# A change to a kernel

A Trainium2 kernel in Tile. Each change is traced through the code before it is run; then its result is given, and at the end why.

## The inputs

The reference program's inputs, by name, type and shape:

~~~text
L0_attn_x: float32 [8, 512, 256]
L0_attn_w_gate: float32 [256, 4]
L0_attn_w_q: float32 [256, 128]
L0_attn_w_k: float32 [4, 256, 128]
L0_attn_w_v: float32 [4, 256, 256]
L0_attn_w_gk1: float32 [4, 256, 16]
L0_attn_w_gk2: float32 [4, 16, 128]
L0_attn_b_gk: float32 [4, 128]
L0_attn_w_ks: float32 [256, 128]
L0_attn_w_vs: float32 [256, 256]
L0_attn_w_gk1s: float32 [256, 16]
L0_attn_w_gk2s: float32 [16, 128]
L0_attn_b_gks: float32 [128]
L0_attn_w_g: float32 [256, 256]
L0_attn_w_o: float32 [256, 256]
L0_attn_norm_w: float32 [64]
L0_ffn_Ws: float32 [256, 8]
L0_ffn_bs: float32 [8]
L0_ffn_W1: float32 [8, 256, 1024]
L0_ffn_b1: float32 [8, 1024]
L0_ffn_W2: float32 [8, 1024, 256]
L0_ffn_b2: float32 [8, 256]
~~~

## The kernel

This version passes the check below. Parts that the changes do not touch are left out, as marked.

~~~python
from contextlib import ExitStack
import concourse.bass as bass
import concourse.tile as tile
from concourse import mybir
from concourse._compat import with_exitstack
F32 = mybir.dt.float32
I32 = mybir.dt.int32
AF = mybir.ActivationFunctionType
ALU = mybir.AluOpType
AX = mybir.AxisListType
P = 128
B, S, D = 8, 512, 256
NC = S // P
# ... lines 14 to 16 left out
H, HK, HV = 4, 32, 64
DK, DV = H * HK, H * HV
# ... lines 19 to 26 left out
CH = 64
# ... lines 28 to 34 left out
E, F = 8, 1024
# ... lines 36 to 38 left out
ROW = D + E
# ... lines 40 to 143 left out
):
# ... lines 145 to 151 left out
        psum["mm"] = way_ctx.enter_context(tc.tile_pool(name=f"mm{way}", bufs=n_mm, space=PSUM))
        psum["acc"] = way_ctx.enter_context(tc.tile_pool(name=f"acc{way}", bufs=2, space=PSUM))
    def bank(name):
        return psum["mm"].tile([P, 512], F32, tag="mm", name=name)
    def aux(name):
        return psum["mm"].tile([P, 512], F32, tag="aux", bufs=2, name=name)
# ... lines 158 to 160 left out
        return psum["mm"].tile([P, 2, 512], F32, tag="pair", bufs=1, name=name)
# ... lines 162 to 169 left out
    ident, ones = C("ident"), C("ones")
# ... lines 171 to 247 left out
    def gate_and_logits(bp, sp, up, b, xnT):
        gate = bp.tile([P, NC, DV], F32, tag="gate", name=f"gate_{b}")
# ... lines 250 to 263 left out
            ls = up.tile([P, NC // 2 * DV], F32, tag="sq", name=f"ls_{b}_{i}")
# ... lines 265 to 319 left out
    def head_norms(sp, up, b, halves):
        ms = sp.tile([P, NC, H], F32, tag="ms", name=f"ms_{b}")
        for i in range(NC // 2):
            sq = up.tile([P, 2, DV], F32, tag="sq", name=f"sq_{b}_{i}")
# ... lines 324 to 331 left out
    def projected_out(up, b, xt, halves, gate, ri):
        for i in range(NC // 2):
            og = up.tile([P, 2, DV], F32, tag="og", name=f"og_{b}_{i}")
# ... lines 335 to 362 left out
    def expert_inputs(bp, sp, b, xt):
        xr = bp.tile([P, NC, ROW], F32, tag="xn", name=f"xr_{b}")
        layernorm(sp, xt, xr, f"f{b}")
        xrT = bp.tile([P, 2, S], F32, tag="xrT", bufs=1, name=f"xrT_{b}")
        transposed(xrT, xr, f"f{b}")
        rp = aux(f"rp_{b}")
# ... lines 369 to 377 left out
        re = sp.tile([P, NC, E], F32, tag="re", name=f"re_{b}")
# ... lines 379 to 384 left out
        rm = sp.tile([P, NC], F32, tag="rm", name=f"rm_{b}")
# ... lines 386 to 394 left out
    def finish(bp, sp, up, b, xt, halves, gate):
        ri = head_norms(sp, up, b, halves)
        projected_out(up, b, xt, halves, gate, ri)
        expert_inputs(bp, sp, b, xt)
    NG = 1 + M // 2
    far = cpool.tile([P, B * NG * NCH], F32, name="far")
    squares = cpool.tile([P, 2 * NS + 1], F32, name="squares")
    def attention_by_chunks():
        with ExitStack() as actx:
            wc = actx.enter_context(tc.tile_pool(name="wc", bufs=1))
            bp = actx.enter_context(tc.tile_pool(name="bp", bufs=2))
            sp = actx.enter_context(tc.tile_pool(name="sp", bufs=2))
            up = actx.enter_context(tc.tile_pool(name="up", bufs=2))
            xp = actx.enter_context(tc.tile_pool(name="xp", bufs=4))
            state = [{} for _ in range(B)]
# ... lines 410 to 413 left out
            at = wc.tile([P, NCH // 2, H, CH], F32, name="at")
# ... lines 415 to 429 left out
            def low_rank(m):
                tp = bank(f"w1t_{m}")
                for k in range(2):
                    nc.tensor.transpose(tp[:LOW, k * P : (k + 1) * P], wgk1[:, k, m, :], ident)
# ... lines 434 to 449 left out
            def turned(dst, src, name, pair=True):
                n = src.shape[1]
                both = two_banks(f"tp_{name}") if pair else None
                for k in range(2):
                    tp = both[:, k, :] if pair else aux(f"tp_{name}_{k}")
                    for c in range(n):
                        nc.tensor.transpose(tp[:, c * P : (c + 1) * P], src[:, c, k * P : (k + 1) * P], ident)
                    if not pair:
                        nc.scalar.copy(dst[:, k, :], tp[:, : n * P])
                if pair:
                    nc.scalar.copy(dst, both[:, :, : n * P])
            def a_moments(b):
                state[b]["of_a"] = moments(sp, state[b]["x"], f"a{b}")
            def a_rows(b):
                q = state[b]
                q["xn"] = bp.tile([P, NC, D], F32, tag="xn", name=f"xn_{b}")
                normalised(q["x"], q["xn"], *q["of_a"])
                q["xrows"] = dpool.tile([1 + S, D], F32, name=f"xrows_{b}")
                nc.sync.dma_start(out=q["xrows"][0:1, :], in_=zero)
                nc.sync.dma_start(out=q["xrows"][1:, :].rearrange("(c p) d -> p c d", p=P), in_=q["xn"])
                q["yrows"] = dpool.tile([1 + M * CAP, DV], F32, name=f"yrows_{b}")
                nc.sync.dma_start(out=q["yrows"][0:1, :], in_=zero)
            def a_turned(b, pair=True):
                q = state[b]
                q["xT"] = bp.tile([P, 2, S], F32, tag="xT", bufs=4, name=f"xnT_{b}")
                turned(q["xT"], q["xn"], f"a{b}", pair)
            def gate_products(b):
                q = state[b]
                q["gate"] = bp.tile([P, NC, DV + M], F32, tag="gate", bufs=3, name=f"gate_{b}")
                for c in range(NC):
                    gp = aux(f"gp_{b}_{c}")
                    for k in range(2):
                        nc.tensor.matmul(
                            gp[:, : DV + M],
# ... lines 484 to 488 left out
                    nc.scalar.copy(q["gate"][:, c, :], gp[:, : DV + M])
            def silu_log(b, i):
                q = state[b]
                ls = q["ls", i] = up.tile([P, NC // 2, DV], F32, tag="sq", name=f"ls_{b}_{i}")
                nc.scalar.activation(ls, q["gate"][:, 2 * i : 2 * i + 2, :DV], AF.Abs)
                nc.scalar.activation(ls, ls, AF.Exp, scale=-1.0)
                nc.scalar.activation(ls, ls, AF.Ln, bias=1.0)
            def silu_sum(b, i):
                q = state[b]
                ls = q["ls", i]
                nc.vector.scalar_tensor_tensor(ls, q["gate"][:, 2 * i : 2 * i + 2, :DV], 0.0, ls, ALU.min, ALU.subtract)
            def silu_exp(b, i):
                nc.scalar.activation(state[b]["ls", i], state[b]["ls", i], AF.Exp)
            def silu(b, i):
                q = state[b]
                gf = q["gate"][:, 2 * i : 2 * i + 2, :DV]
                nc.vector.tensor_tensor(gf, gf, q["ls", i], ALU.mult)
            def chosen(b):
                q = state[b]
                lg_in = q["gate"][:, :, DV:]
                mx = sp.tile([P, NC], F32, tag="mx", name=f"mx_{b}")
                nc.vector.tensor_reduce(mx, lg_in, AX.X, ALU.max)
# ... lines 511 to 527 left out
                nc.vector.tensor_reduce(sel, ahead, AX.X, ALU.add)
# ... lines 529 to 533 left out
            def counted(b):
                q = state[b]
# ... lines 536 to 544 left out
            def placed(b):
                q = state[b]
# ... lines 547 to 572 left out
            def who_product(b):
                q = state[b]
                who = q["who"] = aux(f"whoc_{b}")
# ... lines 576 to 583 left out
            def own_rows(b):
                q = state[b]
# ... lines 586 to 594 left out
            def spread_product(b):
                q = state[b]
                q["spread"] = aux(f"sprdc_{b}")
# ... lines 598 to 604 left out
            def kept_rows(b):
                q = state[b]
# ... lines 607 to 614 left out
                nc.vector.tensor_reduce(q["src_f"], pick, AX.X, ALU.add)
            def kept_tokens(b, *pairs):
                q = state[b]
                for n in pairs:
                    if n % 2 == 0:
                        q["xc", n // 2] = bp.tile([P, NC, D], F32, tag="xc", name=f"xc_{b}_{n // 2}")
                    src = bp.tile([P, 2], I32, tag="src", bufs=4, name=f"src_{b}_{n}")
# ... lines 622 to 624 left out
            def output_places(b):
                q = state[b]
# ... lines 627 to 630 left out
                nc.vector.tensor_reduce(tot, rw, AX.X, ALU.add)
# ... lines 632 to 640 left out
                nc.vector.tensor_reduce(two[:, 0, :], at_row, AX.X, ALU.max)
                nc.vector.tensor_reduce(two[:, 1, :], at_row, AX.X, ALU.add)
                nc.vector.tensor_tensor(two[:, 1, :], two[:, 1, :], two[:, 0, :], ALU.subtract)
                q["two"] = two
                wts = q["wts"] = bp.tile([P, 2, NC], F32, tag="wts", name=f"wts_{b}")
# ... lines 646 to 649 left out
                nc.vector.tensor_reduce(wts[:, 0, :], at_row, AX.X, ALU.add)
                nc.vector.tensor_reduce(wts[:, 1, :], rw, AX.X, ALU.add)
                nc.vector.tensor_tensor(wts[:, 1, :], wts[:, 1, :], wts[:, 0, :], ALU.subtract)
            def outputs_of(b, *tiles):
                q = state[b]
                for c in tiles:
                    y = q["y", c] = bp.tile([P, 2, DV], F32, tag="y", bufs=NC, name=f"y_{b}_{c}")
                    dst = bp.tile([P, 2], I32, tag="dst", bufs=4, name=f"dst_{b}_{c}")
                    nc.vector.tensor_copy(dst, q["two"][:, :, c])
                    for i in range(2):
                        gathered(y[:, i, :], q["yrows"], dst[:, i : i + 1])
            HALVES = range(NC // 2)
            def combined(b, halves=HALVES):
                q = state[b]
                for j in halves:
                    for c in (2 * j, 2 * j + 1):
                        o = q["o"][:, c, :]
                        for i in range(2):
                            nc.vector.scalar_tensor_tensor(
                                o, q["y", c][:, i, :], q["wts"][:, i, c : c + 1], o, ALU.mult, ALU.add
                            )
# ... lines 671 to 676 stand in the diff
                    ms = sp.tile([P, 2 * H], F32, tag="ms", name=f"ms_{b}_{j}")
                    nc.vector.tensor_reduce(ms, q["sq", j].rearrange("p c (h v) -> p (c h) v", h=H), AX.X, ALU.add)
                    q["ri", j] = inv_sqrt(sp, ms, 1.0 / HV, 2 * H, f"o{b}_{j}")
            def o_gated(b, halves=HALVES):
                q = state[b]
                for j in halves:
                    og = q["og", j] = up.tile([P, 2, DV], F32, tag="og", name=f"og_{b}_{j}")
                    nc.vector.tensor_tensor(
                        og.rearrange("p c (h v) -> p (c h) v", h=H),
                        q["o"][:, 2 * j : 2 * j + 2, :].rearrange("p c (h v) -> p (c h) v", h=H),
                        q["ri", j].unsqueeze(2).to_broadcast([P, 2 * H, HV]),
                        ALU.mult,
                    )
                    nc.vector.tensor_tensor(og, og, q["gate"][:, 2 * j : 2 * j + 2, :DV], ALU.mult)
            def o_turned(b, halves=HALVES):
                q = state[b]
                both = two_banks(f"otp_{b}_{halves[0]}")
                if halves[0] == 0:
                    q["ot"] = up.tile([P, 2, 4 * P], F32, tag="ot", bufs=1, name=f"ot_{b}")
                for j in halves:
                    for n in range(4):
                        nc.tensor.transpose(
                            both[:, j, n * P : (n + 1) * P], q["og", j][:, n // 2, n % 2 * P : (n % 2 + 1) * P], ident
                        )
                js = slice(halves[0], halves[-1] + 1)
                nc.scalar.copy(q["ot"][:, js, :], both[:, js, :])
            def o_projected(b, halves=HALVES):
                q = state[b]
                for j in halves:
                    yp = q["yp", j] = aux(f"yp_{b}_{j}")
                    for i in range(2):
                        for k in range(2):
                            n = 2 * i + k
                            nc.tensor.matmul(
                                yp[:, i * D : (i + 1) * D],
# ... lines 712 to 716 left out
            def residual(b, halves=HALVES):
                q = state[b]
                for j in halves:
                    xh = q["x"][:, 2 * j : 2 * j + 2, :].rearrange("p c d -> p (c d)")
                    nc.vector.tensor_tensor(xh, q["yp", j], xh, ALU.add)
                cs = slice(2 * halves[0], 2 * halves[-1] + 2)
                nc.sync.dma_start(out=out[b].rearrange("(c p) d -> p c d", p=P)[:, cs, :], in_=q["x"][:, cs, :])
            def f_moments(b, halves=HALVES):
                for j in halves:
                    state[b]["of_f", j] = moments(sp, state[b]["x"][:, 2 * j : 2 * j + 2, :], f"f{b}_{j}")
            def f_rows(b, halves=HALVES):
                q = state[b]
                if halves[0] == 0:
                    q["xr"] = bp.tile([P, NC, ROW], F32, tag="xn", name=f"xr_{b}")
                for j in halves:
                    cs = slice(2 * j, 2 * j + 2)
                    normalised(q["x"][:, cs, :], q["xr"][:, cs, :], *q["of_f", j])
            def f_turned(b, halves=HALVES):
                q = state[b]
# ... lines 736 to 745 stand in the diff
                            rp[:, c * E : (c + 1) * E],
                            lhsT=q["xrT"][:, k, c * P : (c + 1) * P],
                            rhs=wsel[:, k, :],
                            start=(k == 0),
                            stop=(k == 1),
                        )
# ... lines 752 to 772 stand in the diff
                lo = b * NC % (NT // 2) + c0
                nc.vector.tensor_copy(prob[:, b * 2 // B, :, lo : lo + n].rearrange("p e c -> p c e"), xr[:, :, D:])
                nc.sync.dma_start(out=rows_v[:, b * NC + c0 : b * NC + c0 + n, :], in_=xr)
# ... lines 776 to 790 stand in the diff
                    for m, ts in [(M, slice(0, S))] if same else self.mems:
                        for k in range(2):
                            nc.tensor.matmul(
                                pp[:, ts], lhsT=w(k, m), rhs=self.xT[:, k, ts], start=(k == 0), stop=(k == 1)
                            )
                    return pp
                def tokens(self):
                    u = self.u
                    if self.gi == 0:
                        return
                    self.xT = bp.tile([P, 2, S], F32, tag="xT", bufs=4, name=f"xcT_{u}")
                    turned(self.xT, state[self.b]["xc", self.gi - 1], f"c{u}", False)
                def gates(self):
                    u = self.u
                    if self.gi == 0:
                        self.xT = state[self.b]["xT"]
                    zp = self.projected(lambda k, m: wgk[:, k, m, :], "zp", False)
                    self.az = az = up.tile([P, S], F32, tag="az", bufs=1, name=f"az_{u}")
                    self.rz = rz = up.tile([P, S], F32, tag="rz", bufs=1, name=f"rz_{u}")
# ... lines 810 to 815 left out
                def values(self):
                    self.vals = vbuf[self.i % 2]
                    for i in range(NC // 2):
                        vp = acc_bank(f"vp_{self.u}_{i}")
                        for j in range(2):
                            n = 2 * i + j
                            m = self.mems[n * len(self.mems) // NC][0]
                            for k in range(2):
                                nc.tensor.matmul(
                                    vp[:, j * DV : (j + 1) * DV],
# ... lines 826 to 830 left out
                        for j in range(2):
                            js = slice(j * CH, (j + 1) * CH)
# ... lines 833 to 835 left out
                def decays(self):
                    u, b, gi = self.u, self.b, self.gi
# ... lines 838 to 844 left out
                    self.ka = up.tile([P, S], F32, tag="ka", bufs=1, name=f"ka_{u}")
                    nc.scalar.activation(self.ka, gs, AF.Exp, scale=1.0 / GATE_NORM)
                    self.qa = up.tile([P, S], F32, tag="qa", name=f"qa_{u}")
                    nc.scalar.activation(self.qa, gs, AF.Exp, scale=-1.0 / GATE_NORM)
                    lo = (b * NG + gi) * NCH
                    nc.vector.tensor_tensor(far[:, lo : lo + NCH], mid, g3[:, :, CH - 1], ALU.max)
                    self.wm = wms[gi]
# ... lines 852 to 855 left out
                    nc.scalar.activation(
                        self.wm.rearrange("p v (r c) -> p v r c", r=r)[:, :, :, :used],
                        step.rearrange("p (r c) -> p r c", r=r)[:, :, :used].unsqueeze(1).to_broadcast([P, HV, r, used]),
# ... lines 859 to 866 left out
                def heads_apart(self):
                    self.qh = qh = up.tile([P, 2, S], F32, tag="qh", name=f"qh_{self.u}")
                    for i in range(2):
                        nc.scalar.activation(qh[:, i, :], self.qa, AF.Copy, scale=C("odd")[:, i : i + 1])
                def scores(self):
# ... lines 872 to 874 left out
                    half = CH // 2
                    for c in range(NCH):
                        i, p = c % 2, c // 2
                        for r in range(2):
                            lo = c * CH + r * half
                            js = slice(i * CH + r * half, i * CH + (r + 1) * half)
                            for g in range(2):
                                hs = slice(g * P // 2, (g + 1) * P // 2)
                                queries = self.qh[hs, :, c * CH : (c + 1) * CH]
                                out_ = sc[g][js, p]
                                if r == 1:
                                    queries = queries[:, :, half:].unsqueeze(2).to_broadcast([P // 2, 2, 2, half])
                                    out_ = out_.rearrange("p h (r t) -> p h r t", r=2)
                                nc.tensor.matmul(out_, lhsT=ka[hs, lo : lo + half], rhs=queries, start=True, stop=True)
# ... lines 889 to 894 left out
                def turned_keys(self):
                    tp = bank(f"ktp_{self.u}")
                    for n in range(NC):
                        nc.tensor.transpose(tp[:, n * P : (n + 1) * P], self.ka[:, n * P : (n + 1) * P], ident)
                    self.kn = up.tile([P, S], F32, tag="kn", bufs=1, name=f"kn_{self.u}")
                    nc.scalar.copy(self.kn, tp)
                def direct(self):
                    self.op = [acc_bank(f"op_{self.u}_{g}").rearrange("p (n f) -> p n f", f=P) for g in range(2)]
                    for i in range(2):
                        for c in range(NCH):
                            p, js = c // 2, slice(c % 2 * CH, (c % 2 + 1) * CH)
                            for g in range(2):
                                h = 2 * g + i
                                nc.tensor.matmul(
                                    self.op[g][self.half(g, c), p, i * HV : (i + 1) * HV],
                                    lhsT=at[js, p, h, :],
                                    rhs=self.vals[js, p, c % 2, h * HV : (h + 1) * HV],
                                    start=(i == 0 and p == 0),
                                    stop=False,
                                    skip_group_check=True,
                                )
                def states(self):
# ... lines 917 to 919 left out
                    for p in range(NC):
                        for h in range(H):
                            hs = slice(h * HK, (h + 1) * HK)
                            nc.tensor.matmul(
                                kvs[hs, 2 * p : 2 * p + 2, :],
                                lhsT=kn[:, p * P + h * HK : p * P + (h + 1) * HK],
                                rhs=vals[:, p, :, h * HV : (h + 1) * HV],
# ... lines 927 to 929 left out
                    us = up.tile([P, HV, NCH], F32, tag="us", bufs=1, name=f"us_{u}")
                    nc.vector.tensor_tensor_scan(
                        us.rearrange("p v c -> p (v c)"),
                        kv,
                        self.wm.rearrange("p v c -> p (v c)"),
                        0.0,
                        ALU.add,
                        ALU.mult,
                    )
                    self.st = up.tile([P, NCH, 2, HV], F32, tag="st", bufs=1, name=f"st_{u}")
                    for i in range(2):
                        nc.scalar.activation(
                            self.st[:, :, i, :], us.rearrange("p v c -> p c v"), AF.Copy, scale=C("odd")[:, i : i + 1]
# ... lines 943 to 948 stand in the diff
                            nc.tensor.matmul(
                                self.op[g][self.half(g, c), c // 2, :],
                                lhsT=self.qa[hs, c * CH : (c + 1) * CH],
                                rhs=self.st[hs, c - 1].rearrange("p i v -> p (i v)"),
                                start=False,
# ... lines 954 to 959 stand in the diff
                        nc.vector.tensor_copy(og[i * CH : (i + 1) * CH, :, P:], self.op[1][self.half(1, i)])
                    if gi == 0:
                        state[b]["o"] = og
                        return
                    nc.sync.dma_start(
                        out=state[b]["yrows"][1 + (gi - 1) * S : 1 + gi * S, :].rearrange("(n p) f -> p n f", p=P), in_=og
                    )
            def weight_square(n):
                w = wq if n == 2 * NS else (wk, wv)[n % 2][:, :, n // 2, :]
                size = 2 * (DV if n % 2 and n < 2 * NS else DK)
# ... lines 970 to 976 stand in the diff
            def put(i, slot, rank, fn, *args):
                slots.setdefault((i, slot), []).append((rank, fn, args))
            def run(i, slot):
                for _, fn, args in sorted(slots.pop((i, slot), []), key=lambda w: w[0]):
                    fn(*args)
            for g in groups[2:]:
                put(g.i - 2, "B", 0, g.tokens)
# ... lines 984 to 990 stand in the diff
                    put(NG * b - 5, "W", 9, a_rows, b)
                put(i - 3, "A", 0, a_turned, b, b < B - 1)
                put(i - 3, "B", 1, gate_products, b)
                put(i - 3, "W", 2, chosen, b)
                put(i - 2, "A", 1, counted, b)
                put(i - 2, "V", 0, placed, b)
                put(i - 2, "D", 0, who_product, b)
                put(i - 2, "S", 0, own_rows, b)
                put(i - 2, "Y", 0, spread_product, b)
                put(i - 2, "W", 1, kept_rows, b)
                put(i - 2, "W", 1, kept_tokens, b, 0)
                put(i - 2, "W", 6, kept_tokens, b, 1)
                put(i - 1, "V", 3, kept_tokens, b, 2)
                put(i - 1, "W", 0, kept_tokens, b, 3)
                put(i - 2, "W", 5, output_places, b)
                for n in range(2):
                    put(NG * b - 2, "X", 2, silu_log, b, n)
                    put(NG * b - 2, "W", 7, silu_sum, b, n)
# ... lines 1009 to 1015 stand in the diff
                put(i + 1, "Y", 1, outputs_of, b, 3)
                put(i + 1, "W", 4, combined, b)
# ... lines 1018 to 1032 stand in the diff
                if i > 0:
                    if n:
                        n.gates()
                    run(i, "A")
                    if n:
                        n.logs()
                        n.values()
                    run(i, "V")
                g.scores()
                g.turned_keys()
                if i > 0:
                    run(i, "B")
                    if n:
                        n.decays()
                    run(i, "X")
                g.direct()
                run(i, "D")
                g.states()
                run(i, "S")
                if i > 0 and n:
                    n.keys_and_queries()
                run(i, "Y")
                g.carried()
                if i == 0:
                    run(i, "A")
# ... lines 1058 to 1061 left out
                    run(i, "V")
                    run(i, "B")
                    n.decays()
                    run(i, "X")
# ... lines 1066 to 1068 left out
                run(i, "W")
# ... lines 1070 to 1091 left out
                low_rank(m)
            a_moments(1)
            a_rows(1)
            output_places(0)
            b1p = bank("b1p")
            nc.tensor.transpose(b1p[:, : E * NF], b1r, ident[: E * NF, : E * NF])
            nc.vector.tensor_copy(b1s, b1p[:, : E * NF])
            for i in range(2):
                silu_log(0, i)
                silu_sum(0, i)
                silu_exp(0, i)
                silu(0, i)
            in_turn(groups[0])
# ... lines 1105 to 1118 stand in the diff
            bp = actx.enter_context(tc.tile_pool(name="bpb", bufs=2))
            sp = actx.enter_context(tc.tile_pool(name="spb", bufs=2))
            up = actx.enter_context(tc.tile_pool(name="upb", bufs=1))
            xp = actx.enter_context(tc.tile_pool(name="xpb", bufs=3))
            xs = {0: load_x(xp, 0)}
            wgk2b = wb_.tile([ONE_ROW + 1, NS, DK], F32, name="wgk2b")
            nc.gpsimd.memset(wgk2b, 0.0)
            for m in range(NS):
                up2, bias = (w_gk2[m], b_gk[m : m + 1, :]) if m < M else (w_gk2s, b_gks.unsqueeze(0))
                nc.scalar.dma_start(out=wgk2b[m * LOW : (m + 1) * LOW, m, :], in_=up2)
                nc.scalar.dma_start(out=wgk2b[ONE_ROW : ONE_ROW + 1, m, :], in_=bias)
            more = wb_.tile([P, P + DV], F32, name="more")
            nc.sync.dma_start(out=more, in_=consts[:, n_first:])
# ... lines 1132 to 1135 left out
            at = [wb_.tile([P, H, P], F32, name=f"atb{i}") for i in range(n_at)]
            qbd = [wb_.tile([P, H, S], F32, name=f"qbd{i}") for i in range(n_q)]
            low_t = [wb_.tile([ONE_ROW + 1, S], F32, name=f"low_t{i}") for i in range(2)]
# ... lines 1139 to 1143 left out
            for b in range(B):
                if b + 1 < B:
                    xs[b + 1] = load_x(xp, b + 1)
                xt = xs.pop(b)
                xn = bp.tile([P, NC, D], F32, tag="xn", name=f"xnb_{b}")
                layernorm(sp, xt, xn, f"ab{b}")
                xnT = bp.tile([P, 2, S], F32, tag="xnT", name=f"xnTb_{b}")
                transposed(xnT, xn, f"ab{b}")
                gate, lg = gate_and_logits(bp, sp, up, b, xnT)
# ... lines 1153 to 1158 left out
                qs = bp.tile([P, S], F32, tag="qs", name=f"qs_{b}")
# ... lines 1160 to 1171 left out
                vals = [bp.tile([P, NS, DV], F32, tag="vals", bufs=6, name=f"vals_{b}_{c}") for c in range(NC)]
                for c in range(NC):
                    for i in range(3):
                        n = 2 if i < 2 else 1
                        vp = bank(f"vpb_{b}_{c}_{i}")
                        for k in range(2):
                            nc.tensor.matmul(
                                vp[:, : n * DV],
# ... lines 1180 to 1184 left out
                        for j in range(n):
                            m = 2 * i + j
                            scale = kept[:, c, m : m + 1] if m < M else 1.0
                            nc.scalar.activation(vals[c][:, m, :], vp[:, j * DV : (j + 1) * DV], AF.Copy, scale=scale)
                op = [acc_bank(f"op_{b}_{i}").rearrange("p (c f) -> p c f", c=2) for i in range(NC // 2)]
                for m in range(NS):
# ... lines 1191 to 1200 left out
                    lz = up.tile([P, S], F32, tag="lz", name=f"lz_{u}")
# ... lines 1202 to 1236 left out
                    keys = up.tile([P, S], F32, tag="keys", name=f"keys_{u}")
                    nc.scalar.copy(keys, kp)
                    kt = up.tile([P, S], F32, tag="kt", name=f"kt_{u}")
                    for i in range(2):
                        hs = slice(i * HS, (i + 1) * HS)
                        nc.vector.tensor_tensor(kt[:, hs], keys[:, hs], dec[i][:, NL + 1, :], ALU.mult)
                    qm = qs
                    if m < M:
                        wb = bank(f"wb_{u}")
                        for c in range(NC):
                            nc.tensor.matmul(
                                wb[:, c * P : (c + 1) * P],
                                lhsT=rw[:, c, m : m + 1].to_broadcast([P, P]),
                                rhs=ident,
# ... lines 1251 to 1253 left out
                        qm = up.tile([P, S], F32, tag="qm", name=f"qm_{u}")
                        nc.vector.tensor_tensor(qm, wb, qs, ALU.mult)
                    qt = up.tile([P, S], F32, tag="qt", name=f"qt_{u}")
                    for i in range(2):
                        hs = slice(i * HS, (i + 1) * HS)
                        nc.gpsimd.tensor_tensor(qt[:, hs], qm[:, hs], dec[i][:, NL, :], ALU.mult)
                    qk = up.tile([P, S], F32, tag="qk", bufs=1, name=f"qk_{u}")
                    nc.gpsimd.tensor_tensor(qk, qm, keys, ALU.mult)
                    qb = qbd[(b * NS + m) % n_q]
                    for h in range(H):
                        hs = slice(h * HK, (h + 1) * HK)
# ... lines 1265 to 1269 left out
                    for c in range(NC - 1):
                        nc.tensor.transpose(tp[:, c * P : (c + 1) * P], kt[:, c * P : (c + 1) * P], ident)
                    kn = up.tile([P, (NC - 1) * P], F32, tag="kn", name=f"kn_{u}")
                    nc.scalar.copy(kn, tp[:, : (NC - 1) * P])
                    state = [None]
                    for c in range(NC - 1):
                        if c % 2 == 0:
                            kv = bank(f"kv_{u}_{c}")
                        add = kv[:, (c % 2) * DV : (c % 2 + 1) * DV]
                        nc.tensor.matmul(add, lhsT=kn[:, c * P : (c + 1) * P], rhs=vals[c][:, m, :], start=True, stop=True)
                        st = up.tile([P, DV], F32, tag=f"st{c}", name=f"st_{u}_{c}")
                        nc.vector.tensor_tensor(st, add, heads_c, ALU.mult)
                        if c > 0:
                            end = dec[c // 2][:, NL, (c % 2 + 1) * P - 1 : (c % 2 + 1) * P]
                            nc.vector.scalar_tensor_tensor(st, state[c], end, st, ALU.mult, ALU.add)
                        state.append(st)
                    for c in range(NC):
                        cs = slice(c * P, (c + 1) * P)
                        rel = dec[c // 2][:, :NL, (c % 2) * P : (c % 2 + 1) * P]
                        kd = up.tile([P, NL, P], F32, tag="kd", name=f"kd_{u}_{c}")
                        nc.gpsimd.tensor_tensor(kd, keys[:, cs].unsqueeze(1).to_broadcast([P, NL, P]), rel, ALU.mult)
                        qd = up.tile([P, NL, H, P // 2], F32, tag="qd", name=f"qd_{u}_{c}")
                        for l, size in enumerate(BLOCKS):
                            n, half = P // size, size // 2
                            second = rel[:, l, :].rearrange("p (n t) -> p n t", t=size)[:, :, half:]
                            eng = nc.gpsimd if l % 2 else nc.vector
                            eng.tensor_tensor(
                                qd[:, l].rearrange("p h (n t) -> p h n t", t=half),
                                qb[:, :, cs].rearrange("p h (n t) -> p h n t", t=size)[:, :, :, half:],
                                second.unsqueeze(1).to_broadcast([P, H, n, half]),
# ... lines 1300 to 1303 left out
                        for l, size in enumerate(BLOCKS):
                            n, half = P // size, size // 2
# ... lines 1306 to 1315 left out
                            nc.vector.copy_predicated(
                                a.rearrange("p h (n t) -> p h n t", t=size)[:, :, :, half:],
                                keep_b[:, l * P // 2 : (l + 1) * P // 2]
                                .rearrange("p (n t) -> p n t", t=half)
                                .unsqueeze(1)
                                .to_broadcast([P, H, n, half]),
                                sc.rearrange("p (h n t) -> p h n t", h=H, t=half),
                            )
                        sc = ap[:, 256 : 256 + H]
                        nc.tensor.matmul(sc, lhsT=qk[:, c * P : (c + 1) * P], rhs=C("head"), start=True, stop=True)
                        nc.vector.copy_predicated(
                            a,
                            keep_b[:, NL * P // 2 : KEEP_CH].unsqueeze(1).to_broadcast([P, H, P]),
                            sc.unsqueeze(2).to_broadcast([P, H, P]),
                        )
                        o = op[c // 2][:, c % 2, :]
                        for h in range(H):
                            nc.tensor.matmul(
                                o[:, h * HV : (h + 1) * HV],
                                lhsT=a[:, h, :],
                                rhs=vals[c][:, m, h * HV : (h + 1) * HV],
                                start=(m == 0 and c % 2 == 0 and h == 0),
                                stop=(m == NS - 1 and c == 0 and h == H - 1),
                                skip_group_check=True,
                            )
                        if c > 0:
                            nc.tensor.matmul(
                                o,
                                lhsT=qt[:, c * P : (c + 1) * P],
                                rhs=state[c],
                                start=False,
                                stop=(m == NS - 1),
                                skip_group_check=True,
                            )
                finish(bp, sp, up, b, xt, op, gate)
    def experts(way, beside=None):
        with ExitStack() as ectx:
# ... lines 1353 to 1397 left out
                    nc.tensor.matmul(total[:, :3], lhsT=C("same"), rhs=count, start=True, stop=True)
# ... lines 1399 to 1429 left out
            nc.tensor.matmul(room[:, :2], lhsT=C("same"), rhs=rhs_a, start=True, stop=False)
# ... lines 1431 to 1453 left out
            def find_tokens(e):
# ... lines 1455 to 1472 left out
                for n in range(NT):
                    j = n % 4
                    nc.tensor.matmul(
# ... lines 1476 to 1480 left out
                        skip_group_check=True,
# ... lines 1482 to 1614 left out
~~~

## The check

Each version is built for the chip and then run in the instruction-level simulator with its race detector on. The run must end, and the outputs must be finite and agree with the reference within bounds. A version can fail by a data race, a semaphore race, a deadlock, NaN or inf, wrong values, a read of memory that it has not written, or a refusal by the build. The simulator fills memory that was never written with NaN and refuses most reads of bytes that still belong to an earlier tile. Tile gives a tile its slot at its first write; tiles of one tag take their slots in the order in which the code first writes them, while other ready work may be reordered; a deadlock over slots is found when the kernel is built.

## Change 1, to the kernel above

~~~diff
--- before.py
+++ after.py
@@ -671,6 +671,34 @@
                     sq = q["sq", j] = up.tile([P, 2, DV], F32, tag="sq", name=f"sq_{b}_{j}")
                     half = q["o"][:, 2 * j : 2 * j + 2, :]
                     nc.gpsimd.tensor_tensor(sq, half, half, ALU.mult)
+            def y_sums(b, *tiles):
+                q = state[b]
+                if tiles[0] == 0:
+                    q["ysum"] = bp.tile([P, NC, DV], F32, tag="o_s", name=f"ysum_{b}")
+                for c in tiles:
+                    y = q["y", c]
+                    nc.vector.tensor_scalar(y[:, 0, :], y[:, 0, :], q["wts"][:, 0, c : c + 1], None, ALU.mult)
+                    nc.vector.scalar_tensor_tensor(
+                        q["ysum"][:, c, :], y[:, 1, :], q["wts"][:, 1, c : c + 1], y[:, 0, :], ALU.mult, ALU.add
+                    )
+            def squares_and_gates(b, halves):
+                q = state[b]
+                for j in halves:
+                    cs = slice(2 * j, 2 * j + 2)
+                    q["sq", j] = up.tile([P, 2, DV], F32, tag="sq", name=f"sq_{b}_{j}")
+                    q["og", j] = up.tile([P, 2, DV], F32, tag="og", name=f"og_{b}_{j}")
+                    for g in range(2):
+                        fs = slice(g * P, (g + 1) * P)
+                        half = q["op"][g][:, cs, :]
+                        nc.scalar.activation(q["sq", j][:, :, fs], half, AF.Square)
+                        nc.vector.tensor_tensor(q["og", j][:, :, fs], half, q["gate"][:, cs, fs], ALU.mult)
+            def o_scaled(b, halves):
+                q = state[b]
+                for j in halves:
+                    og = q["og", j].rearrange("p c (h v) -> p (c h) v", h=H)
+                    nc.vector.tensor_tensor(
+                        og, og, q["ri", j].unsqueeze(2).to_broadcast([P, 2 * H, HV]), ALU.mult
+                    )
             def o_norms(b, halves=HALVES):
                 q = state[b]
                 for j in halves:
@@ -736,10 +764,10 @@
                 if halves[0] == 0:
                     q["xrT"] = bp.tile([P, 2, S], F32, tag="xrT", bufs=1, name=f"xrT_{b}")
                 cs = slice(2 * halves[0], 2 * halves[-1] + 2)
-                turned(q["xrT"][:, :, cs.start * P : cs.stop * P], q["xr"][:, cs, :], f"f{b}_{halves[0]}")
+                turned(q["xrT"][:, :, cs.start * P : cs.stop * P], q["xr"][:, cs, :], f"f{b}_{halves[0]}", not B - 3 <= b < B - 1)
             def f_logits(b, halves=HALVES):
                 q = state[b]
-                rp = q["rp"] = aux(f"rp_{b}_{halves[0]}")
+                rp = q["rp", halves[0]] = aux(f"rp_{b}_{halves[0]}")
                 for c in range(2 * halves[0], 2 * halves[-1] + 2):
                     for k in range(2):
                         nc.tensor.matmul(
@@ -752,21 +780,21 @@
             def f_exps(b, halves=HALVES):
                 q = state[b]
                 c0, n = 2 * halves[0], 2 * len(halves)
-                re = q["re"] = sp.tile([P, n, E], F32, tag="re", name=f"re_{b}_{c0}")
+                re = q["re", halves[0]] = sp.tile([P, n, E], F32, tag="re", name=f"re_{b}_{c0}")
                 nc.vector.tensor_tensor(
                     re,
-                    q["rp"][:, c0 * E : (c0 + n) * E].rearrange("p (c e) -> p c e", c=n),
+                    q["rp", halves[0]][:, c0 * E : (c0 + n) * E].rearrange("p (c e) -> p c e", c=n),
                     bsel.unsqueeze(1).to_broadcast([P, n, E]),
                     ALU.add,
                 )
-                rm = q["rm"] = sp.tile([P, n], F32, tag="rm", name=f"rm_{b}_{c0}")
+                rm = q["rm", halves[0]] = sp.tile([P, n], F32, tag="rm", name=f"rm_{b}_{c0}")
                 nc.vector.tensor_reduce(rm, re, AX.X, ALU.max)
                 nc.vector.tensor_tensor(re, re, rm.unsqueeze(2).to_broadcast([P, n, E]), ALU.subtract)
                 nc.scalar.activation(re, re, AF.Exp)
             def f_shares(b, halves=HALVES):
                 q = state[b]
                 c0, n = 2 * halves[0], 2 * len(halves)
-                re, rm, xr = q["re"], q["rm"], q["xr"][:, c0 : c0 + n, :]
+                re, rm, xr = q["re", halves[0]], q["rm", halves[0]], q["xr"][:, c0 : c0 + n, :]
                 nc.vector.tensor_reduce(rm, re, AX.X, ALU.add)
                 nc.vector.reciprocal(rm, rm)
                 nc.vector.tensor_tensor(xr[:, :, D:], re, rm.unsqueeze(2).to_broadcast([P, n, E]), ALU.mult)
@@ -776,15 +804,15 @@
             class Group:
                 def __init__(self, i, b, gi):
                     self.i, self.b, self.gi = i, b, gi
+                    self.last = gi == 0 and b == B - 1
                     self.u = f"{b}_{gi}"
                     if gi == 0:
                         self.mems, self.runs = [(M, slice(0, S))], [range(NCH)]
                     else:
                         self.mems = [(2 * gi - 2 + i, slice(i * CAP, (i + 1) * CAP)) for i in range(2)]
                         self.runs = [range(i * NCH // 2, (i + 1) * NCH // 2) for i in range(2)]
-                @staticmethod
-                def half(g, c):
-                    i = c % 2 if g == 0 else 1 - c % 2
+                def half(self, g, c):
+                    i = c % 2 if g == 0 or self.last else 1 - c % 2
                     return slice(i * CH, (i + 1) * CH)
                 def projected(self, w, name, same):
                     pp = bank(f"{name}_{self.u}")
@@ -943,6 +971,16 @@
                         )
                 def carried(self):
                     u, b, gi = self.u, self.b, self.gi
+                    if self.last:
+                        for g in range(2):
+                            nc.tensor.matmul(
+                                self.op[g],
+                                lhsT=ident,
+                                rhs=state[b]["ysum"][:, :, g * P : (g + 1) * P],
+                                start=False,
+                                stop=False,
+                                skip_group_check=True,
+                            )
                     for c in (c for run in self.runs for c in run[1:]):
                         for g in range(2):
                             hs = slice(g * P // 2, (g + 1) * P // 2)
@@ -954,6 +992,9 @@
                                 stop=True,
                                 skip_group_check=True,
                             )
+                    if self.last:
+                        state[b]["op"] = self.op
+                        return
                     og = bp.tile([P, NC, DV], F32, tag="o_s" if gi == 0 else "o_m", name=f"o_{u}")
                     nc.scalar.copy(og[:, :, :P], self.op[0])
                     for i in range(2):
@@ -970,7 +1011,7 @@
                 sq = up.tile([P, 2 * DV], F32, tag="og", name=f"wsq_{n}")
                 sqv = sq[:, :size].rearrange("p (k f) -> p k f", k=2)
                 nc.scalar.activation(sqv, w, AF.Square, accum_out=squares[:, n : n + 1])
-            kinds = [(b, gi) for b in range(B - 1) for gi in range(NG)] + [(B - 1, gi) for gi in (1, 2, 0)]
+            kinds = [(b, gi) for b in range(B) for gi in (range(NG) if b < B - 2 else (1, 2, 0))]
             groups = [Group(i, *kind) for i, kind in enumerate(kinds)]
             n_groups = len(groups)
             slots = {}
@@ -984,7 +1025,7 @@
             for n in range(2 * NS + 1):
                 put(n + 1, "X", 9, weight_square, n)
             for b in range(1, B):
-                i = NG * b - (b == B - 1)
+                i = NG * b - (b >= B - 2)
                 if b > 1:
                     put(NG * b - 6, "W", 1, load, b)
                     put(NG * b - 5, "W", 4, a_moments, b)
@@ -1009,7 +1050,7 @@
                     put(NG * b - 1, "X", 2, silu_exp, b, n)
                     put(NG * b - 1, "W", 1, silu, b, n)
             for b in range(B - 1):
-                i = NG * b + 2
+                i = NG * b + 2 - (b == B - 2)
                 put(i, "W", 8, outputs_of, b, 0)
                 put(i + 1, "V", 3, outputs_of, b, 1)
                 put(i + 1, "X", 0, outputs_of, b, 2)
@@ -1018,15 +1059,23 @@
                 put(i + 2, "V", 1, o_norms, b)
                 put(i + 2, "W", 2, o_gated, b)
                 put(i + 3, "A", 1, o_turned, b)
-                put(i + 3, "B", 2, o_projected, b)
+                put(i + 3, "D" if b == B - 2 else "B", 2, o_projected, b)
                 put(i + 3, "W", 2, residual, b)
                 put(i + 3, "W", 3, f_moments, b)
-                put(i + 4, "W", 0, f_rows, b)
-                put(i + 5, "A", 0, f_turned, b)
-                put(i + 5, "B", 2, f_logits, b)
-                put(i + 5, "W", 0, f_exps, b)
-                put(i + 5, "W", 3, f_shares, b)
-            put(n_groups - 2, "W", 9, outputs_of, B - 1, *range(NC))
+                if b < B - 2:
+                    put(i + 4, "W", 0, f_rows, b)
+                    put(i + 5, "A", 0, f_turned, b)
+                    put(i + 5, "B", 2, f_logits, b)
+                    put(i + 5, "X" if b == B - 3 else "W", 0, f_exps, b)
+                    put(i + 5, "W", 3, f_shares, b)
+            for slot, work in (("V", f_rows), ("B", f_turned), ("D", f_logits), ("S", f_exps), ("Y", f_shares)):
+                put(n_groups - 1, slot, 1, work, B - 2)
+            put(n_groups - 2, "W", 1, outputs_of, B - 1, 0)
+            put(n_groups - 2, "W", 9, outputs_of, B - 1, 1)
+            put(n_groups - 1, "V", 2, outputs_of, B - 1, 2)
+            put(n_groups - 1, "B", 0, outputs_of, B - 1, 3)
+            put(n_groups - 1, "S", 2, y_sums, B - 1, 0, 1)
+            put(n_groups - 1, "Y", 0, y_sums, B - 1, 2, 3)
             def in_turn(g):
                 i = g.i
                 n = groups[i + 1] if i + 1 < n_groups else None
@@ -1105,14 +1154,13 @@
             with tc.manual_schedule():
                 for g in groups[1:]:
                     in_turn(g)
-            for i, slot in sorted(slots):
-                run(i, slot)
-            for work in (combined, o_norms, o_gated, o_turned, o_projected, residual, f_moments, f_rows, f_turned):
-                for j in HALVES:
-                    work(B - 1, range(j, j + 1))
-            for j in HALVES:
-                for work in (f_logits, f_exps, f_shares):
-                    work(B - 1, range(j, j + 1))
+                assert not slots
+                for work in (
+                    squares_and_gates, o_norms, o_scaled, o_turned, o_projected, residual,
+                    f_moments, f_rows, f_turned, f_logits, f_exps, f_shares,
+                ):
+                    for j in HALVES:
+                        work(B - 1, range(j, j + 1))
     def attention_by_blocks():
         with ExitStack() as actx:
             wb_ = actx.enter_context(tc.tile_pool(name="wb", bufs=1))
~~~

### Trace

1. The diff in order.
 - `y_sums`: new; scales `y` tiles in place, fills `ysum` (pool `bp`, tag `o_s`).
 - `squares_and_gates`, `o_scaled`: new; the first reads PSUM `op` and fills tags `sq` and `og`.
 - `f_turned`: `pair` becomes false for b = 5 and 6, so `aux` banks replace `pair`.
 - `f_logits`, `f_exps`, `f_shares`: `rp`, `re`, `rm` are keyed by `halves[0]`.
 - `Group.half`: no half swap for `self.last`.
 - `carried`: an identity matmul adds `ysum` into `op`; the last group returns with `op` in state.
 - `kinds`: b = 6 also runs 1, 2, 0.
 - Slot schedule: b = 6 preparation moves one turn earlier, its output work too; the b = 7 gathers spread out.
 - Tail: moved into `manual_schedule`, guarded by `assert not slots`.

2. Turn numbers. `self.mems` uses 2*gi-2+i, and (1, 2, 0) lists every group, so NG = 3 and there are 24 groups. b = 6 has turns 18 (gi 1), 19 (gi 2), 20 (gi 0); b = 7 has 21, 22, 23. Preparation uses i = 17 for b = 6 and 20 for b = 7.

3. Are tokens of (6,1) ready? `tokens` sits at 16 B. `kept_tokens(6, 0)` and `(6, 1)` are at 15 W, and pairs 2 and 3 at 16 V and 16 W, before `tokens` of (6,2) at 17 B. `a_rows(6)` at 13 W precedes `a_turned(6)` at 14 A. Everything is written before use.

4. Tag `xT`, four slots. First writes: x6 14A, c5_1 14B, c5_2 15B, c6_1 16B, x7 17A, c6_2 17B, c7_1 19B, c7_2 20B. x6 is now read until turn 19 (`n.gates`, `n.values` of group 20). Does x7 at 17A need the slot of x6? c5_1 was last read in turn 15 and c5_2 in turn 16, so two slots are free. After 17B the live set is x6, c6_1, x7, c6_2: exactly four. c7_1 at 19B follows the last reads of c6_1 (turn 17) and c6_2 (turn 18). A strict rotation would make x7 wait for x6, but allocation comes from free slots at first write, so the count fits.

5. Tags `gate`, `wts`, `xn`, `xc`. Gate 6 arrives at 14 B; gate 3 was last read in `o_gated(3)` at 13 W. Gate 7 at 17 B follows gate 4's end at 16 W. `output_places(6)` is 15 W rank 5, after `combined(4)` at 15 W rank 4; `output_places(7)` is 18 W rank 5, after `combined(5)` rank 4. `xn` has xr_5 (21 W to 22 W) and xr_6 (23 V to 23 Y), at most two. xc_6_0 at 15 W follows the read of xc_5_0 at 14 B. All fit.

6. `aux`, two slots, in fixed order. Turn 14: `gate_products(6)` rank 1 finishes its four copied banks, then `o_projected(3)` rank 2 holds both slots until `residual` in W; nothing in 14 D, S or Y asks for one. Turn 15: `who_product(6)` and `spread_product(6)` meet no held `rp`, since `f_logits` falls at 16, 19 and 22. Turn 22: `f_turned(5)` uses aux in A, `rp_5` is written in B and read by `f_exps` in X, and only then does `o_projected(6)` in D take both, freed by `residual` in W. Turn 23: f_turned, f_logits and f_exps run in B, D, S. No cycle in the printed users.

7. `y`, `sq`, `og`. `outputs_of(6, 0)` at 19 W follows `carried` of turns 18 and 19, which write `yrows`. `combined(6)` at 20 W rank 4 follows `carried` of turn 20 and `silu(7)` rank 1, which frees both `ls` slots of tag `sq`. `o_norms(6)` runs at 21 V. The b = 7 gathers start at 22 W, after `carried` of turn 22; y_6 tiles ended at 20 W.

8. `ysum`. Tag `o_s` has two slots: og(5) ended at 19 W, og(6) at 21 W, so 23 S gets one. `tiles[0] == 0` allocates in S; Y fills chunks 2 and 3; `carried` reads all four afterwards. Each chunk holds y0*w0 + y1*w1, what `combined` would add. The scalars are [P, 1] SBUF columns of `wts`, legal on VectorE.

9. PSUM accumulation in the last group. `direct` starts with `start=(i == 0 and p == 0)`. For g = 1 chunk 0 writes partitions 0-63 and chunk 1 writes 64-127, each clearing its own quadrants once. The Trainium skill's PSUM page says such a start clears bits per bank and written quadrants and later writes overwrite where clear. Over i, p and c all 512 columns in both halves get written, so the identity matmul with start=False accumulates everywhere. `op[g]` is [P, 4, 128] and the rhs [P, 4, 128]: 512 columns, one bank. `carried` then adds to chunks 1 to 7.

10. Could different row tiles collide in one bank? In bank 1, `direct` uses the row half c%2 and `carried` the half g = 1. But the chunk matmuls of `carried` wait for `st`, which ScalarE and VectorE make from the product of the `states` matmuls, and those follow `direct`. Within `direct`, different row halves write different quadrants. Within `carried`, the chunk matmuls of bank g use only row half g, and the identity matmuls use all 128 rows, another tiling mode. No overlap is found.

11. Layout. With no swap, chunk c is at partitions c%2*64 and index c//2, the token layout of `ysum` and `gate`; columns of g are heads 2g and 2g+1, matching `fs`. `squares_and_gates` reads one PSUM input and one SBUF input on VectorE, writes SBUF fp32; `fs` for g = 0, 1 covers all of both tiles. ACT and VectorE reading one bank are serialised by Tile's bank tracking. `o_norms` then reads `sq`, and `o_scaled` applies `ri` per head; the product equals o*ri*gate.

12. The accumulators stay live in two `acc` slots until the tail. With n = None at turn 23 there is no `values` call, and the printed tail takes only `two_banks` and `aux`. The definition of the `states` bank is left out, but it was already used with both `op` banks live.

13. Tail keys and counts. `f_logits` for j = 0 and 1 makes two `rp` in two aux slots under keys 0 and 1; `re` and `rm` have two slots each. The key change prevents j = 1 replacing j = 0. `xrT` is allocated once, at j = 0. `pair` is true for b = 7.

14. `assert not slots`. Highest entries are at 23 (V, B, D, S, Y), all run; `f_shares(5)` lands at 22 W. The lowest is turn 0. `run` pops each, so nothing stays.

15. `wms[gi]` is filled by `n.decays` before `g.states` reads its own. Adjacent groups now read (5,2),(6,1) and (6,0),(7,1); no two neighbours share gi. `f_rows(6)` at 23 V follows `residual(6)` and `f_moments(6)` at 22 W.

16. The riskiest new accesses are x6 held across the allocation of x7, closed by the freed c5 slots, and the identity accumulation, closed by `direct` having written every column. No fault is found in the printed lines; the remaining risk lies in omitted helper tags. The forecast is a pass.

Verdict before the run: it passes the check (chance of passing: 83 in 100).

### Result

The version passed the check. It also gave the right result on a Trainium2 chip.

## Why change 1 passed

A near version deadlocked:

~~~text
DeadlockException: Deadlock detected!
Tile yp_6_1_6567 (needed by I-6568, InstMatmult from kernel.py::738) is waiting for a slot of tag 'aux' of pool 'mm' (bufs=2); all of that tag's slots are held by rp_5_0_6553, yp_6_0_6562.
If the tiles on a line above must be live at the same time, raise bufs= for their tag or give some of them another tag.
  line 1659, in kernel: with _tile.TileContext(nc) as tc:
~~~

From that version to this one (the hunks that bear on the fault; 3 others are left out):

~~~diff
--- before.py
+++ after.py
@@ -1060,5 +1060,5 @@
                 put(i + 2, "W", 2, o_gated, b)
                 put(i + 3, "A", 1, o_turned, b)
-                put(i + 3, "B", 2, o_projected, b)
+                put(i + 3, "D" if b == B - 2 else "B", 2, o_projected, b)
                 put(i + 3, "W", 2, residual, b)
                 put(i + 3, "W", 3, f_moments, b)
@@ -1067,5 +1067,5 @@
                     put(i + 5, "A", 0, f_turned, b)
                     put(i + 5, "B", 2, f_logits, b)
-                    put(i + 5, "W", 0, f_exps, b)
+                    put(i + 5, "X" if b == B - 3 else "W", 0, f_exps, b)
                     put(i + 5, "W", 3, f_shares, b)
             for slot, work in (("V", f_rows), ("B", f_turned), ("D", f_logits), ("S", f_exps), ("Y", f_shares)):
~~~

The tightest place is tag "aux" of pool "mm", with bufs=2, in turn 22. For b = 5 the start is i = 17 and for b = 6 it is i = 19, since `i = NG * b + 2 - (b == B - 2)`. So f_logits(5) at i + 5 and o_projected(6) at i + 3 both fall in turn 22. For smaller b the two fall at 3b + 7 and 3b + 5, which never coincide.

In the near version both stood in slot "B" at rank 2, with b = 5 put first. rp_5_0 kept a bank until f_exps(5) in "W". yp_6_0 took the other, and its reader, `residual`, also stood in "W". yp_6_1 then had no bank, and both releases came later in the fixed order. The message names exactly these holders and this waiter.

Here `"X" if b == B - 3 else "W"` puts f_exps(5) before slot "D", and `"D" if b == B - 2 else "B"` puts o_projected(6) after it. rp_5_0 is released first, and both yp tiles fit. Moving `o_projected(6)` to "D" alone would leave rp_5_0 live beside two yp tiles (not run). The rule comes from the code's bufs=2 and issue order, together with the message.

The trace in hindsight. The forecast was right. Step 6 decided it: it placed f_logits(5) in "B", f_exps(5) in "X" and o_projected(6) in "D" of turn 22, and counted two aux slots. The recount agrees, as do the xT count of four in step 4 and the turns in steps 3, 5 and 7. Step 12 rested on the left-out definition of the `states` bank, and step 6 covered only the printed aux users; the pass settles both for this version. The simulator and the chip run also support the identity accumulation of steps 9 and 10. Step 16 named other places as riskiest, though the near run points to step 6.

To carry over. When a change of group order shifts one batch's turns, recompute which stages now share a turn, and for each tag with few slots check that, when all its slots are held, at least one holder's last reader can run before the next tile's first write.
